# Implicit 2D long convolution, row-wise dot products, and batch normalization

A Trainium2 kernel in raw Bass, and a series of changes to it. Each change is traced through the code, then its result is given.

A small sine network on the tensor, vector and scalar engines first builds the filters, which go through DRAM and return as Toeplitz tiles. Each engine then walks over the pairs (two per channel) with `run_steps`: a static fill, a loop unrolled by 8, and a static tail, every stage trailing by its own lag. The tensor engine forms the two convolution products, the weight product and the partition averages in PSUM; operands are split into high and low parts by the scalar, gpsimd and vector engines. The vector engine also computes row dot products and statistics, and the scalar engine normalizes all but the last channel, which it shares with the vector engine. Counting semaphores, mostly one increment per pair or per channel, order all engines and protect the rings of buffer slots.

## The inputs

The reference program's inputs, by name, type and shape:

~~~text
x: float32 [4, 64, 256, 256]
L0_conv_z: float32 [1, 256, 33]
L0_conv_Xw1: float32 [33, 64]
L0_conv_Xb1: float32 [64]
L0_conv_Xw2: float32 [64, 64]
L0_conv_Xb2: float32 [64]
L0_conv_Xw3: float32 [64, 64]
L0_conv_Xb3: float32 [64]
L0_conv_Xwo: float32 [64, 64]
L0_conv_Xfreq: float32 [1, 64]
L0_conv_Yw1: float32 [33, 64]
L0_conv_Yb1: float32 [64]
L0_conv_Yw2: float32 [64, 64]
L0_conv_Yb2: float32 [64]
L0_conv_Yw3: float32 [64, 64]
L0_conv_Yb3: float32 [64]
L0_conv_Ywo: float32 [64, 64]
L0_conv_Yfreq: float32 [1, 64]
L0_conv_bias: float32 [64]
L1_conv_weights: float32 [64, 256, 256]
L1_conv_gamma: float32 [64]
L1_conv_beta: float32 [64]
~~~

## The kernel

This version passes the check below.

~~~python
import math
from contextlib import ExitStack
import concourse.bass as bass
import numpy as np
from concourse import mybir
F32 = mybir.dt.float32
F32R = mybir.dt.float32r
ALU = mybir.AluOpType
ACT = mybir.ActivationFunctionType
P = 128
BLOCKS = 2
SIDE = P * BLOCKS
EMB = 33
ORDER = 64
PAD = P + SIDE
BN_EPS = 1e-5
COL_ZT, COL_W1 = 0, SIDE
COL_BIAS, COL_FREQ = COL_W1 + P, COL_W1 + P + 3
COL_W2, COL_W3, COL_WO = (COL_FREQ + 1 + i * P for i in range(3))
COL_DECAY = COL_WO + P
COL_CHAN = COL_DECAY + SIDE
ROUND_MAGIC = 1.5 * 2.0 ** 23
TWO_PI_BELOW = float(np.nextafter(np.float32(2.0 * math.pi), np.float32(0.0)))
WARM_FIRST, WARM_LAYER, WARM_TOEPLITZ = 3, 3, 28
UNROLL = 8
LOAD_AHEAD = 4
LAG_T = 1
LAG_W, LAG_U, LAG_Z, LAG_RED = 2, 2, 3, 4
LAG_MEAN = 6
LAG_SPREAD, LAG_POWER, LAG_NORM = 7, 9, 10
LAG_LOAD_XT, LAG_LOAD_T, LAG_LOAD_W, LAG_LOAD_X = 1, 3, 3, 5
LAG_STORE = LOAD_AHEAD + LAG_NORM + 1
END_STEPS = 1
class Step:
    def __init__(self, body, place):
        self.body, self.place = body, place
    def static(self):
        return isinstance(self.body, int)
    def number(self, offset=0):
        return self.body * UNROLL + (self.place + offset)
    def channel(self, offset=0):
        return self.body * (UNROLL // 2) + (self.place // 2 + offset)
    def trail(self, lag):
        return Step(self.body, self.place - lag)
    def first_of_channel(self):
        return self.place % 2 == 0
    def half(self):
        return self.place % 2
    def slot(self, n):
        return self.place % n
    def ring(self, n):
        return self.place // 2 % n
    def turn(self, n):
        return self.body * (UNROLL // (2 * n)) + (self.place // 2 // n + 1)
def run_steps(engine, pairs, fill, last_lag, stage):
    for s in range(fill):
        stage(Step(s // UNROLL, s % UNROLL))
    with engine.Fori(fill // UNROLL, pairs // UNROLL) as body:
        for place in range(UNROLL):
            stage(Step(body, place))
    for s in range(pairs, pairs + last_lag + 1):
        stage(Step(s // UNROLL, s % UNROLL))
def build(nc, x, xt, wt, params, out):
    CH, IMGS = xt.shape[0], xt.shape[2]
    PAIR = IMGS // 2
    PAIRS = CH * 2
    assert IMGS == 4 and PAIRS % UNROLL == 0
    GROUPS = IMGS * BLOCKS
    XR = 4
    NPARAM = params.shape[1]
    def active(st):
        return not st.static() or 0 <= st.number() < PAIRS
    def starts(st):
        return st.first_of_channel() and active(st)
    def ending(st, count):
        return st.static() and PAIRS - count <= st.number() < PAIRS
    def second_pair(st):
        return st.static() and st.number() == 1
    def wait(eng, sem, st, offset):
        if not st.static() or st.number(offset) > 0:
            eng.wait_ge(sem, st.number(offset))
    def wait_chan(eng, sem, st, offset):
        if not st.static() or st.channel(offset) > 0:
            eng.wait_ge(sem, st.channel(offset))
    with ExitStack() as ctx:
        def sb(name, shape, dt=F32):
            return ctx.enter_context(nc.sbuf_tensor(name, shape, dt))
        def ps(name, shape):
            return ctx.enter_context(nc.psum_tensor(name, shape, F32))
        def sem(name):
            return ctx.enter_context(nc.semaphore(name))
        pad_dram = nc.dram_tensor("filters_padded", [2, CH, PAD], F32, kind="Internal")
        par = sb("par", [P, NPARAM])
        freq_turns = sb("freq_turns", [P, 1])
        ones = sb("ones", [P, P], F32R)
        minus_half = sb("minus_half", [P, 1])
        xt_sb = sb("xt_sb", [P, XR, IMGS, BLOCKS, SIDE])
        x_sb = sb("x_sb", [P, 4, BLOCKS, PAIR, SIDE])
        xh = sb("xh", [P, 4, PAIR, BLOCKS, SIDE], F32R)
        xl = sb("xl", [P, 4, PAIR, BLOCKS, SIDE], F32R)
        toep_whole = sb("toep_whole", [P, XR, 2, SIDE])
        toep = sb("toep", [P, 2, 2, 2, SIDE], F32R)
        uh = sb("uh", [P, 2, BLOCKS, PAIR, SIDE], F32R)
        ul = sb("ul", [P, 2, BLOCKS, PAIR, SIDE], F32R)
        z_sb = sb("z_sb", [P, XR, 2, BLOCKS, PAIR, SIDE])
        out_sb = sb("out_sb", [P, 2, BLOCKS, PAIR, SIDE])
        zh = sb("zh", [P, 2, BLOCKS, PAIR, SIDE], F32R)
        zl = sb("zl", [P, 2, BLOCKS, PAIR, SIDE], F32R)
        w_sb = sb("w_sb", [P, 2, BLOCKS, SIDE])
        wh = sb("wh", [P, 2, BLOCKS, SIDE], F32R)
        wl = sb("wl", [P, 2, BLOCKS, SIDE], F32R)
        products = sb("products", [P, 2, BLOCKS, PAIR, SIDE], mybir.dt.bfloat16)
        red = sb("red", [P, XR, GROUPS])
        stat = sb("stat", [P, XR, GROUPS, 6])
        avg_in = sb("avg_in", [P, XR, 3])
        neg_mean = sb("neg_mean", [P, XR, 1])
        dev = sb("dev", [P, XR, 1])
        spacer = sb("spacer", [P, 1])
        veps = sb("veps", [P, XR, 1])
        rstd = sb("rstd", [P, XR, 1])
        gain = sb("gain", [P, XR, 1])
        offset = sb("offset", [P, XR, 1])
        shift = sb("shift", [P, XR, GROUPS])
        early = [z_sb[:, i].rearrange("p c k b w -> p (c k b w)") for i in range(XR)]
        filt = early[2][:, 0:PAD]
        arg, turns, part, hid = (early[3][:, i * SIDE:(i + 1) * SIDE] for i in range(4))
        HALVES = [slice(P * i, P * (i + 1)) for i in range(2)]
        ps_u = ps("ps_u", [P, BLOCKS, PAIR, SIDE])
        ps_z = ps("ps_z", [P, BLOCKS, PAIR, SIDE])
        ps_c = ps("ps_c", [P, BLOCKS, PAIR, SIDE])
        ps_avg = ps("ps_avg", [P, 2])
        first_landed = sem("first_landed")
        weights_landed = sem("weights_landed")
        rest_landed = sem("rest_landed")
        const_ready = sem("const_ready")
        layer_done = sem("layer_done")
        reduced = sem("reduced")
        hid_ready = sem("hid_ready")
        filt_ready = sem("filt_ready")
        filt_stored = sem("filt_stored")
        xt_landed = [sem(f"xt_landed{i}") for i in range(XR)]
        x_landed = [sem(f"x_landed{i}") for i in range(4)]
        t_landed = [sem(f"t_landed{i}") for i in range(XR)]
        w_landed = [sem(f"w_landed{i}") for i in range(2)]
        th_ready = sem("th_ready")
        tl_ready = sem("tl_ready")
        xh_ready = sem("xh_ready")
        xl_ready = sem("xl_ready")
        wh_ready = sem("wh_ready")
        wl_ready = sem("wl_ready")
        u_done = sem("u_done")
        uh_ready = sem("uh_ready")
        ul_ready = sem("ul_ready")
        y_done = sem("y_done")
        z_ready = sem("z_ready")
        zh_ready = sem("zh_ready")
        zl_ready = sem("zl_ready")
        c_done = sem("c_done")
        bn_ready = sem("bn_ready")
        red_ready = sem("red_ready")
        shifted = sem("shifted")
        mean_in = sem("mean_in")
        averaged = sem("averaged")
        neg_mean_ready = sem("neg_mean_ready")
        averages_read = sem("averages_read")
        rstd_ready = sem("rstd_ready")
        dev_ready = sem("dev_ready")
        moment_in = sem("moment_in")
        gain_ready = sem("gain_ready")
        offset_ready = sem("offset_ready")
        shift_ready = sem("shift_ready")
        norm_done = sem("norm_done")
        last_done = sem("last_done")
        last_done_act = sem("last_done_act")
        last_shift = sem("last_shift")
        stored = [sem(f"stored{h}") for h in range(2)]
        def chan_value(kind, st):
            return par[:, bass.ds(st.channel(COL_CHAN + kind * CH), 1)]
        def u_bank(us):
            return ps_c if second_pair(us) else ps_u
        block = ctx.enter_context(nc.Block())
        @block.sync
        def _(sp):
            for start, end, landed in ((0, COL_W2, first_landed), (COL_W2, COL_DECAY, weights_landed),
                                       (COL_DECAY, NPARAM, rest_landed)):
                sp.dma_start(par[:, start:end], params[:, start:end]).then_inc(landed, 16)
            def load_xt(m, slot):
                sp.dma_start(xt_sb[:, slot, :, :, :].rearrange("p b k h -> p (b k h)"),
                             xt[m, :, :, :, :].rearrange("p b k h -> p (b k h)"))\
                    .then_inc(xt_landed[slot], 16)
            def load_x(m, h, slot):
                sp.dma_start(x_sb[:, slot, :, :, :].rearrange("p k b w -> p (k b w)"),
                             x[m, :, h, :, :, :].rearrange("p k b w -> p (k b w)"))\
                    .then_inc(x_landed[slot], 16)
            def load_w(m, slot):
                sp.dma_start(w_sb[:, slot, :, :].rearrange("p k w -> p (k w)"),
                             wt[m, :, :, :].rearrange("p k w -> p (k w)"))\
                    .then_inc(w_landed[slot], 16)
            def load_toeplitz(m, slot):
                src = bass.AP(pad_dram, m * PAD + 1, [[1, P], [CH * PAD, 2], [1, SIDE]])
                sp.dma_start(toep_whole[:, slot, :, :], src).then_inc(t_landed[slot], 16)
            load_xt(0, 0)
            load_w(0, 0)
            load_xt(1, 1)
            sp.wait_ge(filt_ready, 1)
            sp.dma_start(pad_dram[:, :, :].rearrange("f c n -> (f c) n"), filt[:, :])\
                .then_inc(filt_stored, 16)
            sp.wait_ge(filt_stored, 16)
            def stage(st):
                done = st.trail(LAG_STORE)
                if active(done):
                    m, h = done.channel(), done.half()
                    normed = z_sb[:, done.ring(XR), h] if ending(done, 4) else out_sb[:, h]
                    if ending(done, 2):
                        sp.wait_ge(last_done, done.number() - (PAIRS - 2) + 1)
                        sp.wait_ge(last_done_act, done.number() - (PAIRS - 2) + 1)
                    else:
                        wait(sp, norm_done, done, 1)
                    sp.dma_start(out[m, :, h, :, :, :].rearrange("p k b w -> p (k b w)"),
                                 normed.rearrange("p k b w -> p (k b w)"))\
                        .then_inc(stored[h], 16)
                ts = st.trail(LAG_LOAD_T)
                if starts(ts):
                    wait(sp, u_done, ts, -2 * XR + 2)
                    load_toeplitz(ts.channel(), ts.ring(XR))
                ws = st.trail(LAG_LOAD_W)
                if starts(ws) and not (ws.static() and ws.channel() < 1):
                    wait_chan(sp, wl_ready, ws, -1)
                    load_w(ws.channel(), ws.ring(2))
                xs = st.trail(LAG_LOAD_X)
                if active(xs):
                    wait(sp, z_ready, xs, -3)
                    load_x(xs.channel(), xs.half(), xs.slot(4))
                ts = st.trail(LAG_LOAD_XT)
                if starts(ts) and not (ts.static() and ts.channel() < 2):
                    wait(sp, u_done, ts, -2 * XR + 2)
                    load_xt(ts.channel(), ts.ring(XR))
            run_steps(sp, PAIRS, 2 * UNROLL, LAG_STORE, stage)
            for h in range(2):
                sp.wait_ge(stored[h], 16 * CH)
        @block.gpsimd
        def _(pool):
            nc.gpsimd.memset(filt[:, 0:P], 0.0).then_inc(const_ready, 1)
            nc.gpsimd.memset(ones[:, :].bitcast(F32), 1.0 / P).then_inc(const_ready, 1)
            nc.gpsimd.memset(minus_half[:, :], -0.5).then_inc(const_ready, 1)
            nc.gpsimd.memset(avg_in[:, :, :], 0.0).then_inc(const_ready, 1)
            pool.wait_ge(const_ready, 4)
            def shift_means(ms):
                r = ms.ring(XR)
                wait(pool, red_ready, ms, 2)
                wait(pool, bn_ready, ms, 2)
                means = stat[:, r].rearrange("p g (h s) -> p g h s", h=2)[:, :, :, 1]
                nc.gpsimd.tensor_tensor(means, means, red[:, r].unsqueeze(2).broadcast_to([P, GROUPS, 2]),
                                        ALU.add).then_inc(shifted, 1)
            def inverse_deviation(vs, reads):
                r = vs.ring(XR)
                pool.wait_ge(averages_read, reads)
                nc.gpsimd.tensor_tensor(rstd[:, r], veps[:, r], minus_half[:, :], ALU.pow).then_inc(rstd_ready, 1)
            def stage(st):
                vs = st.trail(LAG_POWER)
                if starts(vs) and not ending(vs, 4):
                    inverse_deviation(vs, vs.channel(2))
                ms = st.trail(LAG_MEAN)
                if starts(ms):
                    shift_means(ms)
                ts = st.trail(LAG_T)
                if starts(ts):
                    t = ts.ring(2)
                    wait_chan(pool, th_ready, ts, 1)
                    nc.gpsimd.tensor_tensor(toep[:, t, :, 1], toep_whole[:, ts.ring(XR)],
                                            toep[:, t, :, 0].bitcast(F32), ALU.subtract)\
                        .then_inc(tl_ready, 1)
                if active(st):
                    wait(pool, xh_ready, st, 1)
                    r, h = st.ring(XR), st.half()
                    nc.gpsimd.tensor_tensor(xl[:, st.slot(4)], xt_sb[:, r, PAIR * h:PAIR * (h + 1)],
                                            xh[:, st.slot(4)].bitcast(F32), ALU.subtract)\
                        .then_inc(xl_ready, 1)
                ws = st.trail(LAG_W)
                if starts(ws):
                    r = ws.ring(2)
                    wait_chan(pool, wh_ready, ws, 1)
                    nc.gpsimd.tensor_tensor(wl[:, r], w_sb[:, r], wh[:, r].bitcast(F32),
                                            ALU.subtract).then_inc(wl_ready, 1)
                zs = st.trail(LAG_Z)
                if active(zs) and not ending(zs, 2):
                    wait(pool, zh_ready, zs, 1)
                    r, h = zs.ring(XR), zs.half()
                    nc.gpsimd.tensor_tensor(zl[:, zs.slot(2)], z_sb[:, r, h],
                                            zh[:, zs.slot(2)].bitcast(F32), ALU.subtract)\
                        .then_inc(zl_ready, 1)
            run_steps(pool, PAIRS, 2 * UNROLL, LAG_MEAN - 3, stage)
            inverse_deviation(Step(0, PAIRS - 4), CH)
            shift_means(Step(0, PAIRS - 2))
            inverse_deviation(Step(0, PAIRS - 2), CH + 2)
        @block.scalar
        def _(act):
            for layer in range(3):
                for i, half in enumerate(HALVES):
                    act.wait_ge(reduced, 6 * layer + 6 + i)
                    nc.scalar.activation(hid[:, half], part[:, half], ACT.Sin, scale=TWO_PI_BELOW)\
                        .then_inc(hid_ready, 1)
            def stage(st):
                if active(st):
                    r, h = st.ring(XR), st.half()
                    if h == 0:
                        act.wait_ge(xt_landed[r], st.turn(XR) * 16)
                    wait(act, u_done, st, -3)
                    nc.scalar.activation(xh[:, st.slot(4)], xt_sb[:, r, PAIR * h:PAIR * (h + 1)],
                                         ACT.Copy).then_inc(xh_ready, 1)
                ts = st.trail(LAG_T)
                if starts(ts):
                    r = ts.ring(XR)
                    act.wait_ge(t_landed[r], ts.turn(XR) * 16)
                    wait(act, y_done, ts, -2)
                    nc.scalar.activation(toep[:, ts.ring(2), :, 0], toep_whole[:, r], ACT.Copy)\
                        .then_inc(th_ready, 1)
                ws = st.trail(LAG_W)
                if starts(ws):
                    r = ws.ring(2)
                    act.wait_ge(w_landed[r], ws.turn(2) * 16)
                    wait(act, c_done, ws, -2)
                    nc.scalar.activation(wh[:, r], w_sb[:, r], ACT.Copy).then_inc(wh_ready, 1)
                us = st.trail(LAG_U)
                if active(us):
                    wait(act, u_done, us, 1)
                    wait(act, y_done, us, -1)
                    nc.scalar.activation(uh[:, us.slot(2)], u_bank(us)[:, :, :, :], ACT.Copy)\
                        .then_inc(uh_ready, 1)
                no = st.trail(LAG_NORM)
                if starts(no) and not ending(no, 2):
                    r = no.ring(XR)
                    wait_chan(act, offset_ready, no, 1)
                    nc.scalar.activation(shift[:, r], red[:, r], ACT.Identity, bias=offset[:, r],
                                         scale=gain[:, r]).then_inc(shift_ready, 1)
                if active(no) and not ending(no, 2):
                    if no.first_of_channel():
                        wait_chan(act, shift_ready, no, 1)
                    r, h = no.ring(XR), no.half()
                    to = out_sb[:, h]
                    if ending(no, 4):
                        to = z_sb[:, r, h]
                    elif not no.static() or no.channel() > 0:
                        act.wait_ge(stored[h], no.channel() * 16)
                    for k in range(BLOCKS):
                        for b in range(PAIR):
                            g = (h * BLOCKS + k) * PAIR + b
                            last = nc.scalar.activation(to[:, k, b], z_sb[:, r, h, k, b], ACT.Identity,
                                                        bias=shift[:, r, g:g + 1], scale=gain[:, r])
                    last.then_inc(norm_done, 1)
                zs = st.trail(LAG_Z)
                if active(zs):
                    wait(act, z_ready, zs, 1)
                    wait(act, c_done, zs, -1)
                    r, h = zs.ring(XR), zs.half()
                    nc.scalar.activation(zh[:, zs.slot(2)], z_sb[:, r, h],
                                         ACT.Copy).then_inc(zh_ready, 1)
            run_steps(act, PAIRS, 2 * UNROLL, LAG_NORM, stage)
            act.wait_ge(last_shift, 1)
            for i in range(PAIRS - 2, PAIRS):
                r, h = i // 2 % XR, i % 2
                rows = z_sb[:, r, h, BLOCKS - 1, PAIR - 1]
                g = (h * BLOCKS + BLOCKS - 1) * PAIR + PAIR - 1
                nc.scalar.activation(rows, rows, ACT.Identity, bias=shift[:, r, g:g + 1],
                                     scale=gain[:, r]).then_inc(last_done_act, 1)
        @block.tensor
        def _(pe):
            def mm(o, a, b, start, stop):
                return nc.tensor.matmul(o, a, b, start=start, stop=stop)
            def keep_warm(count):
                for _ in range(count):
                    mm(ps_c[:, 0], ones[:, :], ones[:, :].unsqueeze(1).broadcast_to([P, SIDE * PAIR // P, P]), True, True)
            pe.wait_ge(const_ready, 4)
            keep_warm(WARM_FIRST)
            pe.wait_ge(first_landed, 16)
            for i, half in enumerate(HALVES):
                mm(ps_u[:, i, 0, 0:P], par[0:EMB, COL_W1:COL_W1 + P],
                   par[0:EMB, COL_ZT + half.start:COL_ZT + half.stop], True, True).then_inc(layer_done, 1)
            pe.wait_ge(weights_landed, 16)
            for layer, col in enumerate((COL_W2, COL_W3, COL_WO)):
                keep_warm(WARM_LAYER)
                for i, half in enumerate(HALVES):
                    pe.wait_ge(hid_ready, 2 * layer + 1 + i)
                    mm(ps_u[:, i, 0, 0:P], par[:, col:col + P], hid[:, half], True, True)\
                        .then_inc(layer_done, 1)
            pe.wait_ge(filt_ready, 1)
            keep_warm(WARM_TOEPLITZ)
            def product_y(zs):
                wait(pe, ul_ready, zs, 1)
                wait(pe, z_ready, zs, 0)
                s, t = zs.slot(2), zs.ring(2)
                for a in range(BLOCKS):
                    for h in range(a + 1):
                        cols = slice(P * (a - h), P * (a - h + 1))
                        t_h, t_l = toep[:, t, 0, 0, cols], toep[:, t, 0, 1, cols]
                        mm(ps_z[:, a], t_h, uh[:, s, h], h == 0, False)
                        mm(ps_z[:, a], t_h, ul[:, s, h], False, False)
                        last = mm(ps_z[:, a], t_l, uh[:, s, h], False, h == a)
                last.then_inc(y_done, 1)
            def product_c(cs, bank):
                wait_chan(pe, wl_ready, cs, 1)
                wait(pe, zl_ready, cs, 1)
                s, w = cs.slot(2), cs.ring(2)
                for a in range(BLOCKS):
                    for k in range(BLOCKS):
                        w_h, w_l = wh[:, w, k, P * a:P * (a + 1)], wl[:, w, k, P * a:P * (a + 1)]
                        mm(bank[:, a], w_h, zh[:, s, k], k == 0, False)
                        mm(bank[:, a], w_h, zl[:, s, k], False, False)
                        last = mm(bank[:, a], w_l, zh[:, s, k], False, k == BLOCKS - 1)
                last.then_inc(c_done, 1)
            def average(slot):
                mm(ps_avg[:, :], ones[:, :].bitcast(F32), avg_in[:, slot, 0:2], True, True)\
                    .then_inc(averaged, 1)
            def stage(st):
                us = st.trail(LAG_U)
                if active(us):
                    r, t = us.ring(XR), us.ring(2)
                    if us.first_of_channel():
                        wait_chan(pe, tl_ready, us, 1)
                    wait(pe, xl_ready, us, 1)
                    if not second_pair(us):
                        wait(pe, ul_ready, us, 0)
                    s = us.slot(4)
                    for h in range(BLOCKS):
                        rows = slice(P * h, P * (h + 1))
                        for b in range(PAIR):
                            o = u_bank(us)[:, h, b, :]
                            mm(o, xh[:, s, b, 0, rows], toep[:, t, 1, 0, :], True, False)
                            mm(o, xh[:, s, b, 0, rows], toep[:, t, 1, 1, :], False, False)
                            mm(o, xl[:, s, b, 0, rows], toep[:, t, 1, 0, :], False, False)
                            last = mm(o[:, P:SIDE], xt_sb[:, r, PAIR * us.half() + b, 1, rows],
                                      toep_whole[:, r, 1, 0:P], False, True)
                    last.then_inc(u_done, 1)
                zs = st.trail(LAG_Z)
                if active(zs):
                    product_y(zs)
                cs = st.trail(LAG_RED)
                if active(cs):
                    wait(pe, red_ready, cs, 0)
                    product_c(cs, ps_c)
                ms = st.trail(LAG_MEAN)
                if starts(ms):
                    wait_chan(pe, mean_in, ms, 1)
                    wait_chan(pe, moment_in, ms, 0)
                    wait_chan(pe, averages_read, ms, 0)
                    average(ms.ring(XR))
            run_steps(pe, PAIRS, UNROLL, END_STEPS, stage)
            end = [Step(0, i) for i in range(PAIRS - 2, PAIRS)]
            before, final = CH - 2, CH - 1
            product_y(end[1])
            pe.wait_ge(red_ready, PAIRS - 2)
            product_c(end[0], ps_c)
            pe.wait_ge(mean_in, before + 1)
            pe.wait_ge(moment_in, before)
            pe.wait_ge(averages_read, before)
            average(before % XR)
            product_c(end[1], ps_u)
            pe.wait_ge(moment_in, before + 1)
            pe.wait_ge(averages_read, before + 1)
            average(final % XR)
            pe.wait_ge(mean_in, final + 1)
            pe.wait_ge(averages_read, final + 1)
            average(final % XR)
            pe.wait_ge(moment_in, final + 1)
            pe.wait_ge(averages_read, final + 2)
            average((final + 1) % XR)
        @block.vector
        def _(dve):
            dve.wait_ge(first_landed, 16)
            nc.vector.tensor_scalar(freq_turns[:, :], par[:, COL_FREQ:COL_FREQ + 1], 1.0 / (2.0 * math.pi),
                                    None, ALU.mult).then_inc(reduced, 1)
            for layer in range(3):
                for i, half in enumerate(HALVES):
                    dve.wait_ge(layer_done, 2 * layer + 1 + i)
                    dve.wait_ge(reduced, 6 * layer + 1 + i)
                    nc.vector.tensor_scalar(arg[:, half], ps_u[:, i, 0, 0:P],
                                            par[:, COL_BIAS + layer:COL_BIAS + layer + 1],
                                            freq_turns[:, 0:1], ALU.add, ALU.mult).then_inc(reduced, 1)
                for i, half in enumerate(HALVES):
                    dve.wait_ge(reduced, 6 * layer + 2 + i)
                    nc.vector.tensor_scalar(turns[:, half], arg[:, half], ROUND_MAGIC, ROUND_MAGIC,
                                            ALU.add, ALU.subtract).then_inc(reduced, 1)
                for i, half in enumerate(HALVES):
                    dve.wait_ge(reduced, 6 * layer + 4 + i)
                    if layer > 0:
                        dve.wait_ge(hid_ready, 2 * layer - 1 + i)
                    nc.vector.tensor_tensor(part[:, half], arg[:, half], turns[:, half], ALU.subtract)\
                        .then_inc(reduced, 1)
            dve.wait_ge(layer_done, 8)
            dve.wait_ge(rest_landed, 16)
            dve.wait_ge(const_ready, 4)
            nc.vector.tensor_tensor(filt[:, P:PAD].rearrange("p (i n) -> p i n", i=2), ps_u[:, :, 0, 0:P],
                                    par[:, COL_DECAY:COL_DECAY + SIDE].rearrange("p (i n) -> p i n", i=2),
                                    ALU.mult).then_inc(filt_ready, 1)
            def read_mean(vs):
                nc.vector.tensor_scalar(neg_mean[:, vs.ring(XR)], ps_avg[:, 1:2], -1.0, None, ALU.mult)\
                    .then_inc(neg_mean_ready, 1)
            def variance(vs):
                nc.vector.tensor_scalar(veps[:, vs.ring(XR)], ps_avg[:, 0:1], BN_EPS, None, ALU.add)\
                    .then_inc(averages_read, 1)
            def second_moment(vs):
                r, after = vs.ring(XR), (vs.ring(XR) + 1) % XR
                wait_chan(dve, neg_mean_ready, vs, 1)
                nc.vector.tensor_scalar(dev[:, r], avg_in[:, r, 1:2], neg_mean[:, r], None, ALU.add)\
                    .then_inc(dev_ready, 1)
                wait_chan(dve, dev_ready, vs, 1)
                nc.vector.tensor_scalar(avg_in[:, after, 0:1], dev[:, r], dev[:, r], avg_in[:, r, 2:3],
                                        ALU.mult, ALU.add).then_inc(moment_in, 1)
            def gain_and_offset(vs):
                r = vs.ring(XR)
                wait_chan(dve, rstd_ready, vs, 1)
                nc.vector.tensor_scalar(gain[:, r], rstd[:, r], chan_value(1, vs), None, ALU.mult)\
                    .then_inc(gain_ready, 1)
                wait_chan(dve, gain_ready, vs, 1)
                nc.vector.tensor_scalar(offset[:, r], neg_mean[:, r], gain[:, r], chan_value(2, vs),
                                        ALU.mult, ALU.add).then_inc(offset_ready, 1)
            def mean_of_partition(ms):
                r = ms.ring(XR)
                wait_chan(dve, shifted, ms, 1)
                nc.vector.memset(spacer[:, :], 0.0)
                nc.vector.bn_aggr(avg_in[:, r, 1:3], stat[:, r].rearrange("p g s -> p (g s)"))\
                    .then_inc(mean_in, 1)
            def whole_z(zs):
                r, h = zs.ring(XR), zs.half()
                dve.wait_ge(x_landed[zs.slot(4)], zs.turn(2) * 16)
                wait(dve, norm_done, zs, 1 - 2 * XR)
                wait(dve, y_done, zs, 1)
                nc.vector.scalar_tensor_tensor(
                    out=z_sb[:, r, h].rearrange("p k b w -> p (k b w)"),
                    in0=x_sb[:, zs.slot(4)].rearrange("p k b w -> p (k b w)"),
                    scalar=chan_value(0, zs), in1=ps_z[:, :, :, :].rearrange("p k b w -> p (k b w)"),
                    op0=ALU.mult, op1=ALU.add).then_inc(z_ready, 1)
            def low_z(zs):
                wait(dve, zh_ready, zs, 1)
                wait(dve, zl_ready, zs, 0)
                nc.vector.tensor_tensor(zl[:, zs.slot(2)], z_sb[:, zs.ring(XR), zs.half()],
                                        zh[:, zs.slot(2)].bitcast(F32), ALU.subtract)\
                    .then_inc(zl_ready, 1)
            def reduce_rows(cs, bank):
                r, h = cs.ring(XR), cs.half()
                wait(dve, c_done, cs, 1)
                for k in range(BLOCKS):
                    for b in range(PAIR):
                        g = (h * BLOCKS + k) * PAIR + b
                        last = nc.vector.tensor_tensor_reduce(
                            products[:, cs.slot(2), k, b], z_sb[:, r, h, k, b], bank[:, k, b],
                            1.0 / math.sqrt(SIDE), 0.0, ALU.mult, ALU.add, red[:, r, g:g + 1])
                last.then_inc(red_ready, 1)
            def statistics(zs):
                wait(dve, z_ready, zs, 1)
                r, h = zs.ring(XR), zs.half()
                for k in range(BLOCKS):
                    for b in range(PAIR):
                        last = nc.vector.bn_stats(stat[:, r, (h * BLOCKS + k) * PAIR + b],
                                                  z_sb[:, r, h, k, b])
                last.then_inc(bn_ready, 1)
            def stage(st):
                vs = st.trail(LAG_SPREAD)
                if starts(vs):
                    wait_chan(dve, averaged, vs, 1)
                    read_mean(vs)
                    variance(vs.trail(2))
                    second_moment(vs)
                gs = st.trail(LAG_NORM)
                if starts(gs):
                    gain_and_offset(gs)
                ms = st.trail(LAG_MEAN)
                if starts(ms):
                    mean_of_partition(ms)
                us = st.trail(LAG_U)
                if active(us):
                    wait(dve, uh_ready, us, 1)
                    nc.vector.tensor_tensor(ul[:, us.slot(2)], u_bank(us)[:, :, :, :],
                                            uh[:, us.slot(2)].bitcast(F32), ALU.subtract)\
                        .then_inc(ul_ready, 1)
                zs = st.trail(LAG_Z)
                if active(zs):
                    whole_z(zs)
                cs = st.trail(LAG_RED)
                if active(cs):
                    reduce_rows(cs, ps_c)
                if active(zs) and not ending(zs, 2):
                    statistics(zs)
            run_steps(dve, PAIRS, 2 * UNROLL, END_STEPS, stage)
            end = [Step(0, i) for i in range(PAIRS - 2, PAIRS)]
            before, final = Step(0, PAIRS - 4), Step(0, PAIRS - 2)
            low_z(end[0])
            whole_z(end[1])
            gain_and_offset(Step(0, PAIRS - 8))
            mean_of_partition(before)
            statistics(end[0])
            low_z(end[1])
            reduce_rows(end[0], ps_c)
            dve.wait_ge(averaged, CH - 1)
            read_mean(before)
            variance(before.trail(2))
            second_moment(before)
            statistics(end[1])
            gain_and_offset(before.trail(2))
            dve.wait_ge(averaged, CH)
            variance(before)
            reduce_rows(end[1], ps_u)
            gain_and_offset(before)
            mean_of_partition(final)
            dve.wait_ge(averaged, CH + 1)
            read_mean(final)
            variance(final)
            second_moment(final)
            dve.wait_ge(averaged, CH + 2)
            variance(final)
            gain_and_offset(final)
            r = final.ring(XR)
            dve.wait_ge(offset_ready, CH)
            nc.vector.tensor_scalar(shift[:, r], red[:, r], gain[:, r], offset[:, r], ALU.mult, ALU.add)\
                .then_inc(last_shift, 1)
            dve.wait_ge(last_shift, 1)
            for h in range(2):
                for k in range(BLOCKS):
                    for b in range(PAIR - (k == BLOCKS - 1)):
                        g = (h * BLOCKS + k) * PAIR + b
                        rows = z_sb[:, r, h, k, b]
                        last = nc.vector.tensor_scalar(rows, rows, gain[:, r], shift[:, r, g:g + 1],
                                                       ALU.mult, ALU.add)
                last.then_inc(last_done, 1)
def decay_rows(channels):
    t = np.linspace(0.0, 1.0, SIDE).astype(np.float32)
    deltas = np.linspace(math.log(0.01) / 1.5, math.log(0.01) / 0.3, channels).astype(np.float32)
    decay = np.exp((-t[None, :] * np.abs(deltas)[:, None]).astype(np.float32))
    return np.concatenate([decay, decay / np.float32(2 * SIDE)]).astype(np.float32)
def kernel(**inputs):
    import concourse.bacc as bacc
    from concourse.bass_utils import run_bass_kernel_spmd
    a = {k: np.asarray(v) for k, v in inputs.items()}
    x = a["x"]
    imgs, ch = x.shape[:2]
    x_in = np.ascontiguousarray(
        x.reshape(2, imgs // 2, ch, BLOCKS, P, SIDE).transpose(2, 4, 0, 3, 1, 5))
    xt_in = np.ascontiguousarray(
        x.reshape(imgs, ch, BLOCKS, P, BLOCKS, P)[:, :, :, ::-1, :, ::-1].transpose(1, 5, 0, 4, 2, 3)
    ).reshape(ch, P, imgs, BLOCKS, SIDE)
    wt_in = np.ascontiguousarray(
        a["L1_conv_weights"].reshape(ch, SIDE, BLOCKS, P).transpose(0, 3, 2, 1))
    params = np.zeros((P, COL_CHAN + 3 * ch), np.float32)
    params[0:EMB, COL_ZT:COL_ZT + SIDE] = a["L0_conv_z"][0].T
    params[0:EMB, COL_W1:COL_W1 + ORDER] = a["L0_conv_Xw1"]
    params[0:EMB, COL_W1 + ORDER:COL_W1 + P] = a["L0_conv_Yw1"]
    for col, name in ((COL_W2, "w2"), (COL_W3, "w3"), (COL_WO, "wo")):
        params[0:ORDER, col:col + ORDER] = a["L0_conv_X" + name]
        params[ORDER:P, col + ORDER:col + P] = a["L0_conv_Y" + name]
    for i, name in enumerate(("b1", "b2", "b3", "freq")):
        params[0:ORDER, COL_BIAS + i] = a["L0_conv_X" + name].reshape(-1)
        params[ORDER:P, COL_BIAS + i] = a["L0_conv_Y" + name].reshape(-1)
    params[:, COL_DECAY:COL_DECAY + SIDE] = decay_rows(ch)
    for i, name in enumerate(("L0_conv_bias", "L1_conv_gamma", "L1_conv_beta")):
        params[:, COL_CHAN + i * ch:COL_CHAN + (i + 1) * ch] = a[name][None, :]
    arrays = {"x_in": x_in, "xt_in": xt_in, "wt_in": wt_in, "params_in": params}
    nc = bacc.Bacc("TRN2", target_bir_lowering=False, num_devices=1)
    args = [nc.dram_tensor(n, v.shape, mybir.dt.from_np(v.dtype), kind="ExternalInput").ap()
            for n, v in arrays.items()]
    out = nc.dram_tensor("out", x_in.shape, F32, kind="ExternalOutput").ap()
    build(nc, *args, out)
    r = run_bass_kernel_spmd(nc, [arrays], core_ids=[0])
    y = r.results[0]["out"]
    return np.ascontiguousarray(y.transpose(2, 4, 0, 3, 1, 5)).reshape(x.shape)
~~~

## The check

Each version is built for the chip and then run in the instruction-level simulator with its race detector on. The run must end, and the outputs must be finite and agree with the reference within bounds. A version can fail by a data race (a PSUM bank conflict among them), a semaphore race, a deadlock, NaN or inf, wrong values, a read of memory that it has not written, or a refusal by the build. The simulator fills memory that was never written with NaN and refuses most reads of bytes that still belong to an earlier tile.

## Change 1, to the kernel above

~~~diff
--- before.py
+++ after.py
@@ -370,7 +370,7 @@
             def keep_warm(count):
                 for _ in range(count):
                     mm(ps_c[:, 0], ones[:, :], ones[:, :].unsqueeze(1).broadcast_to([P, SIDE * PAIR // P, P]), True, True)
-            pe.wait_ge(const_ready, 4)
+            pe.wait_ge(const_ready, 3)
             keep_warm(WARM_FIRST)
             pe.wait_ge(first_landed, 16)
             for i, half in enumerate(HALVES):
@@ -488,7 +488,7 @@
                         .then_inc(reduced, 1)
             dve.wait_ge(layer_done, 8)
             dve.wait_ge(rest_landed, 16)
-            dve.wait_ge(const_ready, 4)
+            dve.wait_ge(const_ready, 3)
             nc.vector.tensor_tensor(filt[:, P:PAD].rearrange("p (i n) -> p i n", i=2), ps_u[:, :, 0, 0:P],
                                     par[:, COL_DECAY:COL_DECAY + SIDE].rearrange("p (i n) -> p i n", i=2),
                                     ALU.mult).then_inc(filt_ready, 1)
~~~

The change lowers the `const_ready` wait from 4 to 3 on the tensor engine before `keep_warm` and on the vector engine before the `filt` product. Two things are to be checked: whether a `const_ready` count of 3 means the memsets of `filt` and `ones` have landed, and whether every access to `avg_in` on those two engines is ordered after its memset by some other chain of waits.

`const_ready` is raised only by the gpsimd engine, which issues its memsets in the order `filt`, `ones`, `minus_half`, `avg_in`, each adding 1. The Trainium skill's page "GPSIMD Engine Reference" states that a core starts the next instruction once its share of the current one is finished, and that an instruction completes when all eight cores are done. Completions therefore follow issue order, and a count of 3 covers `filt[:, 0:P]` and `ones`. `keep_warm` reads only `ones`. The vector product writes the other columns, `filt[:, P:PAD]`, and its `filt_ready` carries the zeroed part on to the DMA.

`avg_in` is the fourth memset. On the vector engine its first access is `bn_aggr` for channel 0, which waits for `shifted` at 1. The gpsimd engine raises `shifted` only after its own `pool.wait_ge(const_ready, 4)`. The tensor engine's first `average` reads `avg_in[:, 0, 0:2]` after `mean_in` reaches 1, which that `bn_aggr` raises. `second_moment` follows `averaged` at 1, further along the same chain, so every access is ordered after the memset.

Verdict: it passes the check.

Result: the version passed the check.

## Change 2, to the kernel above

~~~diff
--- before.py
+++ after.py
@@ -289,10 +289,7 @@
                     nc.gpsimd.tensor_tensor(zl[:, zs.slot(2)], z_sb[:, r, h],
                                             zh[:, zs.slot(2)].bitcast(F32), ALU.subtract)\
                         .then_inc(zl_ready, 1)
-            run_steps(pool, PAIRS, 2 * UNROLL, LAG_MEAN - 3, stage)
-            inverse_deviation(Step(0, PAIRS - 4), CH)
-            shift_means(Step(0, PAIRS - 2))
-            inverse_deviation(Step(0, PAIRS - 2), CH + 2)
+            run_steps(pool, PAIRS, 2 * UNROLL, LAG_MEAN, stage)
         @block.scalar
         def _(act):
             for layer in range(3):
@@ -356,7 +353,7 @@
                     nc.scalar.activation(zh[:, zs.slot(2)], z_sb[:, r, h],
                                          ACT.Copy).then_inc(zh_ready, 1)
             run_steps(act, PAIRS, 2 * UNROLL, LAG_NORM, stage)
-            act.wait_ge(last_shift, 1)
+            act.wait_ge(shift_ready, CH)
             for i in range(PAIRS - 2, PAIRS):
                 r, h = i // 2 % XR, i % 2
                 rows = z_sb[:, r, h, BLOCKS - 1, PAIR - 1]
~~~

The change replaces the three gpsimd calls after the loop with a `run_steps` tail of `LAG_MEAN`, and makes the scalar engine wait for `shift_ready` at `CH` instead of `last_shift`. Two things are to be checked: whether `rstd_ready` reaches every count that `gain_and_offset` waits for in the last two channels, and whether `shift_ready` receives `CH` increments.

`filt` fills `[2, CH, PAD]` from 128 partitions, so `CH` is 64 and `PAIRS` is 128. `rstd_ready` rises only in `inverse_deviation`. The tail now runs `stage` for steps 128 to 134, and `LAG_POWER` is 9, so `vs` reaches pair 125. Pair 122 passes at step 131; pair 124 is stopped by `not ending(vs, 4)`, and pair 126 is never reached. Channels 0 to 61 give 62 increments, and no call follows the loop.

`gain_and_offset(before.trail(2))` needs 62 and passes. `gain_and_offset(before)`, channel 62, needs 63 and the vector engine stops. `offset_ready` stays at 62, so the scalar engine waits for 63 at step 134. `mean_of_partition(final)` is never issued, `mean_in` stays at 63, and the tensor engine waits for 64. The gpsimd engine has nothing left that adds to `rstd_ready`: deadlock.

`shift_ready` is a second fault. `not ending(no, 2)` limits it to channels 0 to 62, at most 63 against `CH`. The scalar engine stands at `offset_ready` before that wait, so the first fault is met first.

Verdict: it deadlocks.

Result: the version deadlocked.

~~~text
DeadlockException: Deadlock detected!
simulate(): machine quiescent with 28 timeline(s) still parked — deadlock:
  core 0 I-1113: parked on SemWait { wait: SyncWait { sync_type: semaphore, id: 148, ant_name: Some("offset_ready"), wait_mode: sem_ge_imm, wait_value: Some(63), wait_reg: None }, receive_overhead_ns: 8 }
  core 0 I-1115: parked on DeviceAcquire { device: Engine { engine: Activation, component: WAIT_STAGE }, role: OTHER, parts: DeviceParts { mask: 65535, mode: 0 } }
  core 0 I-1116: parked on DeviceAcquire { device: Engine { engine: Activation, component: WAIT_STAGE }, role: OTHER, parts: DeviceParts { mask: 65535, mode: 0 } }
  core 0 I-1117: parked on DeviceAcquire { device: Engine { engine: Activation, component: WAIT_STAGE }, role: OTHER, parts: DeviceParts { mask: 65535, mode: 0 } }
[cut]
~~~

## Change 3, to the kernel above

~~~diff
--- before.py
+++ after.py
@@ -115,7 +115,6 @@
         avg_in = sb("avg_in", [P, XR, 3])
         neg_mean = sb("neg_mean", [P, XR, 1])
         dev = sb("dev", [P, XR, 1])
-        spacer = sb("spacer", [P, 1])
         veps = sb("veps", [P, XR, 1])
         rstd = sb("rstd", [P, XR, 1])
         gain = sb("gain", [P, XR, 1])
@@ -172,7 +171,6 @@
         norm_done = sem("norm_done")
         last_done = sem("last_done")
         last_done_act = sem("last_done_act")
-        last_shift = sem("last_shift")
         stored = [sem(f"stored{h}") for h in range(2)]
         def chan_value(kind, st):
             return par[:, bass.ds(st.channel(COL_CHAN + kind * CH), 1)]
@@ -245,13 +243,6 @@
             nc.gpsimd.memset(minus_half[:, :], -0.5).then_inc(const_ready, 1)
             nc.gpsimd.memset(avg_in[:, :, :], 0.0).then_inc(const_ready, 1)
             pool.wait_ge(const_ready, 4)
-            def shift_means(ms):
-                r = ms.ring(XR)
-                wait(pool, red_ready, ms, 2)
-                wait(pool, bn_ready, ms, 2)
-                means = stat[:, r].rearrange("p g (h s) -> p g h s", h=2)[:, :, :, 1]
-                nc.gpsimd.tensor_tensor(means, means, red[:, r].unsqueeze(2).broadcast_to([P, GROUPS, 2]),
-                                        ALU.add).then_inc(shifted, 1)
             def inverse_deviation(vs, reads):
                 r = vs.ring(XR)
                 pool.wait_ge(averages_read, reads)
@@ -262,7 +253,12 @@
                     inverse_deviation(vs, vs.channel(2))
                 ms = st.trail(LAG_MEAN)
                 if starts(ms):
-                    shift_means(ms)
+                    r = ms.ring(XR)
+                    wait(pool, red_ready, ms, 2)
+                    wait(pool, bn_ready, ms, 2)
+                    means = stat[:, r].rearrange("p g (h s) -> p g h s", h=2)[:, :, :, 1]
+                    nc.gpsimd.tensor_tensor(means, means, red[:, r].unsqueeze(2).broadcast_to([P, GROUPS, 2]),
+                                            ALU.add).then_inc(shifted, 1)
                 ts = st.trail(LAG_T)
                 if starts(ts):
                     t = ts.ring(2)
@@ -289,9 +285,9 @@
                     nc.gpsimd.tensor_tensor(zl[:, zs.slot(2)], z_sb[:, r, h],
                                             zh[:, zs.slot(2)].bitcast(F32), ALU.subtract)\
                         .then_inc(zl_ready, 1)
-            run_steps(pool, PAIRS, 2 * UNROLL, LAG_MEAN - 3, stage)
+            run_steps(pool, PAIRS, 2 * UNROLL, LAG_MEAN, stage)
+            inverse_deviation(Step(0, PAIRS - 6), CH - 1)
             inverse_deviation(Step(0, PAIRS - 4), CH)
-            shift_means(Step(0, PAIRS - 2))
             inverse_deviation(Step(0, PAIRS - 2), CH + 2)
         @block.scalar
         def _(act):
@@ -356,7 +352,7 @@
                     nc.scalar.activation(zh[:, zs.slot(2)], z_sb[:, r, h],
                                          ACT.Copy).then_inc(zh_ready, 1)
             run_steps(act, PAIRS, 2 * UNROLL, LAG_NORM, stage)
-            act.wait_ge(last_shift, 1)
+            act.wait_ge(shift_ready, CH)
             for i in range(PAIRS - 2, PAIRS):
                 r, h = i // 2 % XR, i % 2
                 rows = z_sb[:, r, h, BLOCKS - 1, PAIR - 1]
@@ -517,7 +513,6 @@
             def mean_of_partition(ms):
                 r = ms.ring(XR)
                 wait_chan(dve, shifted, ms, 1)
-                nc.vector.memset(spacer[:, :], 0.0)
                 nc.vector.bn_aggr(avg_in[:, r, 1:3], stat[:, r].rearrange("p g s -> p (g s)"))\
                     .then_inc(mean_in, 1)
             def whole_z(zs):
@@ -612,8 +607,8 @@
             r = final.ring(XR)
             dve.wait_ge(offset_ready, CH)
             nc.vector.tensor_scalar(shift[:, r], red[:, r], gain[:, r], offset[:, r], ALU.mult, ALU.add)\
-                .then_inc(last_shift, 1)
-            dve.wait_ge(last_shift, 1)
+                .then_inc(shift_ready, 1)
+            dve.wait_ge(shift_ready, CH)
             for h in range(2):
                 for k in range(BLOCKS):
                     for b in range(PAIR - (k == BLOCKS - 1)):
~~~

The change inlines `shift_means`, lengthens the gpsimd tail, adds an `inverse_deviation` call for `PAIRS - 6`, removes `spacer`, and replaces `last_shift` with `shift_ready`. Two things are to be checked: whether `rstd_ready` rises exactly once per channel, so each `gain_and_offset` reads its own `rstd`, and whether each `shift_ready` wait identifies the intended `shift` write with two engines incrementing it.

`CH` is 64 and `PAIRS` 128. At step 131 the gpsimd `stage` has `vs` at pair 122, channel 61, which `not ending(vs, 4)` lets through, so the stages alone raise `rstd_ready` to 62. `inverse_deviation(Step(0, PAIRS - 6), CH - 1)` is pair 122 again: it rewrites `rstd[:, 1]` and makes the count 63. Channel 62, slot 2, becomes the 64th increment and channel 63 the 65th.

On the vector engine `gain_and_offset(before)` is channel 62. It waits for `rstd_ready` at 63 and reads `rstd[:, 2]`. The repeated channel 61 meets that wait while the `pow` that writes slot 2 may be outstanding, and the slot may still hold channel 58. No line orders this read after that write: a data race.

`shift_ready` gets 63 scalar increments and one from the vector engine, which does add up to `CH`. The vector engine's last news of the scalar engine before that is `zh_ready` at 128, from step 130, so its increment can stand in for channel 61's. This second fault comes later: the increment follows `gain_and_offset(final)`.

Verdict: it fails with a data race.

Result: the version failed with a data race.

~~~text
RaceCondition: Single-core race (core 0)
READ(rstd) without proper synchronization with prior op WRITE(rstd) which is Pool instruction #519, but this READ is only synchronized with Pool instructions through #518.
Prior Instruction I-644 :  PL TensorTensor wait:S[averages_read]>=64 out=[dt.float32@rstd_set+2:[[4, 128], [1, 1]]] in=[dt.float32@veps_set+2:[[4, 128], [1, 1]], dt.float32@minus_half_set:[[1, 128], [1, 1]]] op=AluOpType.pow  update:S[rstd_ready]++1
[cut]
~~~
